# A change to a kernel

A Trainium2 kernel in Tile for eight cores. Each change is traced through the code before it is run; then its result is given, and at the end why.

## The inputs

From the reference program:

~~~python
kernel_name = 'mk_hybrid_d1_jaxref_r8_0824bc'
~~~

The reference program's inputs, by name, type and shape, before any split over the cores:

~~~text
L0_attn_a_x: bfloat16 [1, 1024, 512]
L0_attn_a_wq: bfloat16 [512, 512]
L0_attn_a_wk: bfloat16 [512, 512]
L0_attn_a_wv: bfloat16 [512, 512]
L0_attn_a_wo: bfloat16 [512, 512]
L0_attn_b_Wq: bfloat16 [4096, 512]
L0_attn_b_Wk: bfloat16 [1024, 512]
L0_attn_b_Wv: bfloat16 [1024, 512]
L0_attn_b_Wo: bfloat16 [512, 4096]
L0_attn_b_q_norm_w: bfloat16 [128]
L0_attn_b_k_norm_w: bfloat16 [128]
L0_ffn_W_base: bfloat16 [512, 512]
L0_ffn_b_base: bfloat16 [512]
L0_ffn_W_router: bfloat16 [8, 512]
L0_ffn_lora_A: bfloat16 [8, 16, 512]
L0_ffn_lora_B: bfloat16 [8, 512, 16]
~~~

## The kernel

This version passes the check below. Parts that the changes do not touch are left out, as marked.

~~~python
import math
import ml_dtypes
import numpy as np
import concourse.bass as bass
from concourse import mybir
BF = mybir.dt.bfloat16
F32 = mybir.dt.float32
AF = mybir.ActivationFunctionType
AX = mybir.AxisListType
OP = mybir.AluOpType
G8 = [list(range(8))]
ALL = ("core_a", "core_b", "hbm")
NEG = -1e30
def input_shard_spec():
    return {
        "L0_attn_a_wq": (ALL, None),
        "L0_attn_a_wk": (ALL, None),
        "L0_attn_a_wv": (ALL, None),
        "L0_attn_b_Wq": (ALL, None),
        "L0_attn_b_Wk": (ALL, None),
        "L0_attn_b_Wv": (ALL, None),
        "L0_attn_b_Wo": (None, ALL),
    }
def _tables():
    t = np.arange(1024, dtype=np.float64).reshape(8, 128).T
    trig = np.concatenate([np.cos(t), np.sin(t)], axis=1).astype(np.float32)
    u = np.arange(1024)[None, :] - 896 - np.arange(128)[:, None]
    rel = np.where(u <= 0, -u.astype(np.float32), np.float32(-NEG)).astype(np.float32)
    d = np.arange(1024)[None, :] - np.arange(128)[:, None]
    relk = np.where(d >= 0, -d.astype(np.float32), np.float32(NEG)).astype(np.float32)
    start = 2 ** (-(2 ** (-(math.log2(32) - 3))))
    sl = np.array([start * start**i for i in range(32)], dtype=np.float32)
    slopes = np.broadcast_to(sl.reshape(8, 1, 4), (8, 128, 4)).copy()
    i = np.arange(128)
    mask_q = np.where(i[None, :] <= i[:, None], 0.0, NEG).astype(np.float32)
    packed = np.concatenate([np.eye(128, dtype=np.float32), mask_q, mask_q.T, (i[:, None] <= i[None, :]).astype(np.float32)], axis=1).astype(ml_dtypes.bfloat16)
    return trig, rel, relk, slopes, packed
def kernel(tc, ins, outs):
    nc = tc.nc
# ... lines 40 to 44 left out
    slopes_d = nc.inline_tensor(slopes_np, name="slopes")
    packed_d = nc.inline_tensor(packed_np, name="packed")
    from contextlib import ExitStack
    with ExitStack() as es:
        es.enter_context(tc.manual_schedule(engines={mybir.EngineType.SP}))
        cst = es.enter_context(tc.sbuf_pool(name="cst", bufs=1))
        wrk = es.enter_context(tc.sbuf_pool(name="wrk", bufs=2))
        phase = {}
        def open_psum(name, nbig, nmid, nmisc):
            if phase:
                phase["es"].close()
            phase["es"] = ExitStack()
            phase["ps"] = phase["es"].enter_context(tc.psum_pool(name=name, bufs=1))
            phase["n"] = (nbig, nmid, nmisc)
            phase["id"] = name
            es.push(lambda *a, e=phase["es"]: e.close() if phase.get("es") is e else None)
        def big():
            return phase["ps"].tile([128, 1024], F32, name="big" + phase["id"], tag="big", bufs=phase["n"][0])
        def mid(shape, dt):
            return phase["ps"].tile(shape, dt, name="mid" + phase["id"], tag="mid", bufs=phase["n"][1])
        def misc(shape, dt):
            return phase["ps"].tile(shape, dt, name="misc" + phase["id"], tag="misc", bufs=phase["n"][2])
        open_psum("pa", 1, 3, 3)
        x_in = ins["L0_attn_a_x"][0]
        xn = cst.tile([128, 8, 512], BF, name="xn")
        packb = cst.tile([128, 512], BF, name="packb")
        wqk = cst.tile([128, 512], BF, name="wqk")
        wv = cst.tile([64, 512], BF, name="wv")
        trig = cst.tile([128, 2, 8], F32, name="trig_s")
        nc.sync.dma_start(out=xn[:, 0, :], in_=x_in[0:128])
        nc.scalar.dma_start(out=packb[:], in_=packed_d[:, :])
        nc.sync.dma_start(out=wqk[0:64], in_=ins["L0_attn_a_wq"][:, :])
        nc.scalar.dma_start(out=wqk[64:128], in_=ins["L0_attn_a_wk"][:, :])
        nc.sync.dma_start(out=wv[:], in_=ins["L0_attn_a_wv"][:, :])
        nc.scalar.dma_start(out=trig[:].rearrange("p a b -> p (a b)"), in_=trig_d[:, :])
        nc.sync.dma_start(out=xn[:, 1, :], in_=x_in[128:256])
        nc.sync.dma_start(out=xn[:, 2:4, :], in_=x_in[256:512].rearrange("(j p) c -> p j c", p=128))
        nc.sync.dma_start(out=xn[:, 4:8, :], in_=x_in[512:1024].rearrange("(j p) c -> p j c", p=128))
        xT = cst.tile([128, 4, 1024], BF, name="xT")
        for c in range(4):
            nc.sync.dma_start_transpose(out=xT[:, c, 512:1024], in_=x_in[512:1024, 128 * c:128 * c + 128])
        def weight_T(name, src, rows=512):
            t = cst.tile([128, 4, rows], BF, name=name)
            for c in range(4):
                nc.sync.dma_start_transpose(out=t[:, c, :], in_=src[:, 128 * c:128 * c + 128])
            return t
        relk = cst.tile([128, 1024], F32, name="relk_s")
        nc.sync.dma_start(out=relk[:], in_=relk_d[:, :])
        pid = nc.sync.partition_id()
        slope = cst.tile([128, 4], F32, name="slope")
        nc.sync.dma_start(out=slope[:], in_=slopes_d[bass.ds(pid, 1), :, :].rearrange("o p f -> (o p) f"))
        woT = weight_T("woT", ins["L0_attn_a_wo"])
        wbT = weight_T("wbT", ins["L0_ffn_W_base"])
        wqT = weight_T("wqT", ins["L0_attn_b_Wq"])
        wobT = weight_T("wobT", ins["L0_attn_b_Wo"])
        la_n = cst.tile([128, 512], BF, name="la_n")
        nc.sync.dma_start(out=la_n[:], in_=ins["L0_ffn_lora_A"][:, :, :].rearrange("e r d -> (e r) d"))
        wr_n = cst.tile([8, 512], BF, name="wr_n")
        nc.sync.dma_start(out=wr_n[:], in_=ins["L0_ffn_W_router"][:, :])
        lb_n = cst.tile([128, 8, 4, 16], BF, name="lb_n")
        nc.sync.dma_start(out=lb_n[:].rearrange("p e a r -> p (e a) r"), in_=ins["L0_ffn_lora_B"][:, :, :].rearrange("e (a p) r -> p (e a) r", p=128))
        wkv_n = cst.tile([128, 2, 512], BF, name="wkv_n")
        nc.sync.dma_start(out=wkv_n[:, 0, :], in_=ins["L0_attn_b_Wk"][:, :])
        nc.sync.dma_start(out=wkv_n[:, 1, :], in_=ins["L0_attn_b_Wv"][:, :])
        bb = cst.tile([1, 512], BF, name="bb")
        nc.sync.dma_start(out=bb[:], in_=ins["L0_ffn_b_base"][:].unsqueeze(0))
        nw = cst.tile([128, 2], BF, name="nw")
        nc.sync.dma_start(out=nw[:, 0:1], in_=ins["L0_attn_b_q_norm_w"][:].unsqueeze(1))
        nc.sync.dma_start(out=nw[:, 1:2], in_=ins["L0_attn_b_k_norm_w"][:].unsqueeze(1))
        rel = cst.tile([128, 1024], F32, name="rel_s")
        nc.sync.dma_start(out=rel[:], in_=rel_d[:, :])
        XR = cst.tile([128, 512], BF, name="XR")
        x_rows = x_in.rearrange("(j r p) f -> r j p f", j=8, r=8)[bass.ds(pid, 1)]
        for j in range(8):
            nc.sync.dma_start(out=XR[16 * j:16 * j + 16], in_=x_rows[0, j])
        ident = packb[:, 0:128]
        mask_q = packb[:, 128:256]
        mask_k = packb[:, 256:384]
        tri = packb[:, 384:512]
        mhalf = cst.tile([128, 8], F32, name="mhalf")
        nc.vector.memset(mhalf[:], -0.5)
        phalf = cst.tile([128, 4], F32, name="phalf")
        nc.vector.memset(phalf[:], 0.5)
        ones = cst.tile([128, 128], BF, name="ones")
        nc.vector.memset(ones[:], 1.0)
        wsc = cst.tile([128, 1], F32, name="wsc")
        nc.vector.memset(wsc[0:64], 0.25)
        nc.vector.memset(wsc[64:128], 1.0)
        mask_k4 = cst.tile([128, 4, 128], BF, name="mask_k4")
        stage = cst.tile([128, 8, 640], BF, name="stage")
        vaug = cst.tile([128, 8, 4, 17], BF, name="vaug")
# ... lines 136 to 138 left out
        nc.vector.memset(kst[:, 0:5, :, 16], 1.0)
        nc.gpsimd.memset(stage[:, 5:8, :], 0.0)
        nc.gpsimd.memset(kst[:, 5:8, :, 16], 1.0)
        nc.gpsimd.memset(vaug[:], 1.0)
        def evict(dst, src, eng):
            if eng == "a":
                nc.scalar.copy(dst, src)
            else:
                nc.vector.tensor_copy(dst, src)
        def transpose4(dst, src_of, eng, rows=128, n=4):
            pt = misc([128, n, 128], BF)
            for i in range(n):
                nc.tensor.transpose(pt[:, i, 0:rows], src_of(i), ident[0:rows, 0:rows])
            evict(dst, pt[:, :, 0:rows], eng)
        def merge_lists(*lists):
            items = []
            for n, (steps, lo, hi) in enumerate(lists):
                for i, f in enumerate(steps):
                    items.append((lo + (hi - lo) * (i + 0.5) / len(steps), n, i, f))
            items.sort(key=lambda e: e[:3])
            return [e[3] for e in items]
        def run(steps):
            for f in steps:
                f()
        wsum = cst.tile([128, 2], F32, name="wsum")
        wscr = cst.tile([64, 512], BF, name="wscr")
        wng = cst.tile([128, 2], F32, name="wng")
        wqk_c = cst.tile([128, 512], BF, name="wqk_c")
        wv_c = cst.tile([64, 512], BF, name="wv_c")
        wqkvT = cst.tile([128, 4, 192], BF, name="wqkvT")
        FAST = 4
        rst = cst.tile([128, 8], F32, name="rst")
        cs8 = cst.tile([128, 8, 2], F32, name="cs8")
        KT = cst.tile([128, 1024], BF, name="KT")
        Qz = cst.tile([128, 8, 4, 128], BF, name="Qz")
        sums_a = cst.tile([128, 8, 4], F32, name="sums_a")
        Oa = cst.tile([128, 8, 64], BF, name="Oa")
        R1 = cst.tile([128, 8, 64], BF, name="R1")
        ve8 = cst.tile([128, 8], F32, name="ve8")
        def stats(j):
            st = wrk.tile([128, 6], F32, name="bnst", tag="bnst")
            mv = wrk.tile([128, 2], F32, name="bnmv", tag="bnmv")
            nc.vector.bn_stats(st[:], xn[:, j, :])
            nc.vector.bn_aggr(mv[:], st[:])
            nc.vector.tensor_scalar(ve8[:, j:j + 1], mv[:, 1:2], 1e-5, None, OP.add)
        def rstds(j0, j1):
            nc.gpsimd.tensor_tensor(rst[:, j0:j1], ve8[:, j0:j1], mhalf[:, 0:j1 - j0], OP.pow)
            return nc.vector.tensor_mul(cs8[:, j0:j1, :].rearrange("p j i -> p i j"), trig[:, :, j0:j1], rst[:, j0:j1].unsqueeze(1).to_broadcast([128, 2, j1 - j0]))
        def xpose(j, eng):
            transpose4(xT[:, :, 128 * j:128 * j + 128], lambda i: xn[:, j, 128 * i:128 * i + 128], eng)
        proj_act = [None]
        def proj(j):
# ... lines 191 to 193 left out
            A = wrk.tile([128, 8, 8, 2], F32, name="ropeA", tag="ropeA", bufs=3)
            B = wrk.tile([128, 8, 8, 2], F32, name="ropeB", tag="ropeB", bufs=3)
# ... lines 196 to 202 left out
        def flip_k(j):
            pt = misc([128, 128], BF)
            nc.tensor.transpose(pt[:], stage[:, j, 512:640], ident)
            nc.vector.tensor_copy(KT[:, 128 * j:128 * j + 128], pt[:])
        def flip_q(j):
            pt = misc([128, 4, 128], BF)
            for h in range(4):
                nc.tensor.transpose(pt[:, h, :], stage[:, j, 128 * h:128 * h + 128], ident)
            nc.vector.tensor_copy(Qz[:, j], pt[:])
        n2q = cst.tile([128, 4, 4], F32, name="n2q")
        n2k = cst.tile([128, 8, 4], F32, name="n2k")
        k2 = cst.tile([128, 4], BF, name="k2")
        km = cst.tile([4, 1], F32, name="km")
        dg = cst.tile([4, 4], F32, name="dg")
        onesf = cst.tile([4, 128], F32, name="onesf")
        nc.vector.memset(onesf[:], 1.0)
        c2 = cst.tile([128, 4, 4], F32, name="c2")
        cb = cst.tile([128, 4, 4], F32, name="cb")
        def norms_k(j0, j1):
            n = j1 - j0
            sq = wrk.tile([128, n, 4, 16], BF, name="sqk", tag="sqk")
            nc.vector.tensor_tensor(sq[:], kst[:, j0:j1, :, 0:16], kst[:, j0:j1, :, 0:16], OP.mult)
            nc.vector.reduce_sum(n2k[:, j0:j1, :], sq[:], axis=AX.X)
        def norms_q(j):
            sq = wrk.tile([128, 4, 16], BF, name="sqq", tag="sqq")
            nc.vector.tensor_tensor(sq[:], qst[:, j, :, 0:16], qst[:, j, :, 0:16], OP.mult)
            nc.vector.reduce_sum(n2q[:, j - 4, :], sq[:], axis=AX.X)
            nc.vector.tensor_scalar(n2q[:, j - 4, :], n2q[:, j - 4, :], 1e-12, None, OP.add)
            pool_last[0] = nc.gpsimd.tensor_tensor(c2[:, j - 4, :], n2q[:, j - 4, :], phalf[:], OP.pow)
        def kmax():
            nc.vector.reduce_max(k2[:], n2k[:].rearrange("p j h -> p h j"), axis=AX.X)
            pt = misc([4, 128], BF)
            nc.tensor.transpose(pt[:], k2[:], ident)
            nc.vector.reduce_max(km[:], pt[:], axis=AX.X)
            nc.vector.tensor_scalar(km[:], km[:], 1.0404, 1e-12, OP.mult, OP.add)
            pool_last[0] = nc.gpsimd.tensor_tensor(kmr[:], km[:], phalf[0:4, 0:1], OP.pow)
        sc3 = cst.tile([128, 3, 4, 4], F32, name="sc3")
        smx = cst.tile([128, 4, 4], F32, name="smx")
        def samples_a():
            for n, kk in enumerate((kst[:, 4:8, :, 0:16], kst[:, 0:1, :, 0:16].to_broadcast([128, 4, 4, 16]), kst[:, 1:2, :, 0:16].to_broadcast([128, 4, 4, 16]))):
                sq = wrk.tile([128, 4, 4, 16], BF, name="sqs", tag="sqs", bufs=2)
                nc.vector.tensor_tensor(sq[:], qst[:, 4:8, :, 0:16], kk, OP.mult)
                nc.vector.reduce_sum(sc3[:, n], sq[:], axis=AX.X)
            nc.vector.tensor_tensor(smx[:], sc3[:, 0], sc3[:, 1], OP.max)
            nc.vector.tensor_tensor(smx[:], smx[:], sc3[:, 2], OP.max)
        pool_last = [None]
        kmr = cst.tile([4, 1], F32, name="kmr")
        def bound_a():
            nc.vector.tensor_scalar(dg[:], ident[0:4, 0:4], kmr[:], None, OP.mult)
            kb = misc([128, 4], F32)
            nc.tensor.matmul(kb[:], lhsT=onesf[:], rhs=dg[:], start=True, stop=True)
            nc.vector.tensor_tensor(cb[:], c2[:], kb[:].unsqueeze(1).to_broadcast([128, 4, 4]), OP.mult)
            nc.vector.tensor_scalar(qst[:, 4:8, :, 16], cb[:], -1.0, 74.0, OP.mult, OP.add)
        def max_pass_a(j):
            n = (j + 1) * 128
            steps = []
            def pair(hp):
                S = big()
                for i in range(2):
                    nc.tensor.matmul(S[:, 512 * i:512 * i + n], lhsT=Qz[:, j, hp + i, :], rhs=KT[:, 0:n], start=True, stop=True)
                    nc.tensor.matmul(S[:, 512 * i + n - 128:512 * i + n], lhsT=ident, rhs=mask_q, start=False, stop=True, skip_group_check=True)
                nc.vector.reduce_max(qst[:, j, hp:hp + 2, 16], S[:].rearrange("p (a b) -> p a b", a=2)[:, :, 0:n], axis=AX.X, negate=True)
            def single(h):
                S = big()
                nc.tensor.matmul(S[:, 512:n], lhsT=Qz[:, j, h, :], rhs=KT[:, 512:n], start=True, stop=True)
                nc.tensor.matmul(S[:, n - 128:n], lhsT=ident, rhs=mask_q, start=False, stop=True, skip_group_check=True)
                nc.tensor.matmul(S[:, 0:512], lhsT=Qz[:, j, h, :], rhs=KT[:, 0:512], start=True, stop=True)
                nc.vector.reduce_max(qst[:, j, h, 16:17], S[:, 0:n], axis=AX.X, negate=True)
# ... lines 271 to 279 left out
        def exp_pass_a(j, exact):
            box = {}
            def group(kb):
                if "PT" not in box:
                    box["PT"] = wrk.tile([128, 8, 4, 128], BF, name="PTa", tag="PT")
                PT = box["PT"]
                S = mid([128, 4, 128], F32)
                last_pe[0] = nc.tensor.matmul(S[:].rearrange("p a b -> p (a b)"), lhsT=KT[:, 128 * kb:128 * kb + 128], rhs=Qz[:, j].rearrange("p a b -> p (a b)"), start=True, stop=True)
                if kb == j and exact:
                    nc.tensor.matmul(S[:].rearrange("p a b -> p (a b)"), lhsT=ident, rhs=mask_k4[:].rearrange("p a b -> p (a b)"), start=False, stop=True, skip_group_check=True)
                last_act[0] = nc.scalar.activation(PT[:, kb], S[:], AF.Exp)
                if kb == j and not exact:
                    last_dve[0] = nc.vector.scalar_tensor_tensor(PT[:, kb], PT[:, kb], 3e38, tri.unsqueeze(1).to_broadcast([128, 4, 128]), OP.min, OP.mult)
            def pv(hs):
                if hs[0] == 0:
                    box["O"] = misc([128, 4, 17], F32)
                O = box["O"]
                for h in hs:
                    for kb in range(j + 1):
                        nc.tensor.matmul(O[:, h, :], lhsT=box["PT"][:, kb, h, :], rhs=vaug[:, kb, h, :], start=kb == 0, stop=kb == j)
            def norm():
                O = box["O"]
                nc.vector.tensor_scalar(sums_a[:, j, :], O[:, :, 16], 1e-37, None, OP.max)
                rec = wrk.tile([128, 4], F32, name="reca", tag="reca")
                nc.vector.reciprocal(rec[:], sums_a[:, j, :])
                nc.vector.tensor_mul(Oa[:, j, :].rearrange("p (h d) -> p h d", h=4), O[:, :, 0:16], rec[:].unsqueeze(2).to_broadcast([128, 4, 16]))
# ... lines 306 to 341 left out
        xs = {}
        tl = {}
# ... lines 344 to 371 left out
        decay = cst.tile([128, 8, 4, 128], BF, name="decay")
        def make_decay(h):
            nc.scalar.activation(decay[:, :, h, :], relk[:].rearrange("p (a b) -> p a b", a=8), AF.Exp, scale=slope[:, h:h + 1])
# ... lines 375 to 384 left out
        smin = cst.tile([128, 1], F32, name="smin")
        nc.vector.tensor_reduce(smin[:], smx[:].rearrange("p a b -> p (a b)"), axis=AX.X, op=OP.min)
        sbad = cst.tile([128, 1], BF, name="sbad")
# ... lines 388 to 390 left out
        flag_a = cst.tile([1, 1], mybir.dt.int32, name="flag_a")
# ... lines 392 to 407 left out
        flip_q(3)
        run(merge_lists((xs[3], 0.0, 1.0), (tl[2] + [lambda: flip_q(7)], 0.1, 0.9)))
        run(merge_lists((xs[6], 0.0, 1.0), (tl[3], 0.1, 0.9)))
        fx = [last_pe[0].ins, last_dve[0].ins]
        arT = cst.tile([128, 4, 136], BF, name="arT")
        lbc = cst.tile([128, 4, 8, 16], BF, name="lbc")
        lbT = cst.tile([128, 512], BF, name="lbT")
        wkvT = cst.tile([128, 4, 256], BF, name="wkvT")
        bbc = cst.tile([128, 512], F32, name="bbc")
        wqk_s = cst.tile([128, 1], F32, name="wqk_s")
        def prep_bbc():
            bbp = misc([128, 512], F32)
            nc.tensor.matmul(bbp[:], lhsT=ones[0:1, :], rhs=bb[:], start=True, stop=True)
            nc.vector.tensor_copy(bbc[:], bbp[:])
        def prep_w():
            nc.vector.tensor_mul(wqk_s[:], nw[:, 0:1], nw[:, 1:2])
            nc.vector.tensor_scalar(wqk_s[:], wqk_s[:], 1.0 / math.sqrt(128.0), None, OP.mult)
        prep = [
            lambda: transpose4(arT[:, :, 0:128], lambda i: la_n[:, 128 * i:128 * i + 128], "v"),
            lambda: transpose4(arT[:, :, 128:136], lambda i: wr_n[:, 128 * i:128 * i + 128], "v", rows=8),
            lambda: nc.vector.tensor_copy(lbc[:], lb_n[:].rearrange("p e a r -> p a e r")),
            lambda: transpose4(lbT[:].rearrange("p (a b) -> p a b", a=4), lambda i: lbc[:, i].rearrange("p e r -> p (e r)"), "v"),
            lambda: transpose4(wkvT[:, :, 0:128], lambda c: wkv_n[:, 0, 128 * c:128 * c + 128], "v"),
            lambda: transpose4(wkvT[:, :, 128:256], lambda c: wkv_n[:, 1, 128 * c:128 * c + 128], "v"),
            prep_bbc,
            prep_w,
        ]
        guard = [woT, wbT, wqT, wobT]
        gscr = cst.tile([128, 4], BF, name="gscr")
        with tc.issue_after(nc.gpsimd.tensor_copy(gscr[:], Oa[:, 4, 0:4]).ins):
            for i, t in enumerate(guard):
                nc.gpsimd.tensor_copy(R1[:, 0, 4 * i:4 * i + 4], t[:, :, 0])
        with tc.collective(replica_groups=G8, shared_outs=[R1[:]], sems=1) as cc:
            tot = 0
            def send(j):
                return cc.remote_dma_broadcast_einops(R1[16 * j:16 * j + 16], Oa[:, j, :], remote_sem=cc.sems[0], rearrange="R (S p) f -> S p R f")
            for j in range(6):
                tot += send(j)
            with tc.issue_after(fx[0]), tc.issue_after(fx[1]):
                run(merge_lists((xs[7], 0.0, 1.0), (tl[6], 0.1, 0.7), (prep, 0.3, 0.95)))
            tot += send(6)
            run(tl[7])
            last_act_fence = last_act[0].ins
            tot += send(7)
            cc.wait_inc(cc.sems[0], tot, acquire=[R1[:]])
        open_psum("pb", 2, 2, 2)
        def centre(x, sm, out):
            mn = wrk.tile([128, 1], F32, name="mn", tag="mn")
            nc.vector.tensor_scalar(mn[:], sm[:], -1.0 / 512, None, OP.mult)
            scr = wrk.tile([128, 512], BF, name="scr", tag="scr")
            vs = wrk.tile([128, 1], F32, name="vs", tag="vs")
            nc.scalar.activation(scr[:], x[:], AF.Square, bias=mn[:], accum_out=vs[:])
            if out is not None:
                nc.vector.tensor_scalar(out[:], x[:], mn[:], None, OP.add)
            ve = wrk.tile([128, 1], F32, name="ve", tag="ve")
            nc.vector.tensor_scalar(ve[:], vs[:], 1.0 / 512, 1e-5, OP.mult, OP.add)
            rs = wrk.tile([128, 1], F32, name="rs", tag="rs")
            nc.gpsimd.tensor_tensor(rs[:], ve[:], mhalf[:, 0:1], OP.pow)
            return mn, rs
        def flip4(dst, src):
            for i, eng in ((0, "v"), (2, "a")):
                pt = misc([128, 2, 128], BF)
                for k in range(2):
                    nc.tensor.transpose(pt[:, k, :], src[:, 128 * (i + k):128 * (i + k) + 128], ident)
                evict(dst[:, i:i + 2, :], pt[:], eng)
        def ffn(x, sm, dst, dsum):
            xc = wrk.tile([128, 512], BF, name="xc", tag="xh")
            mn = wrk.tile([128, 1], F32, name="mn", tag="mn")
            nc.vector.tensor_scalar(mn[:], sm[:], -1.0 / 512, None, OP.mult)
            nc.vector.tensor_scalar(xc[:], x[:], mn[:], None, OP.add)
            scr = wrk.tile([128, 512], BF, name="scr", tag="scr")
            vs = wrk.tile([128, 1], F32, name="vs", tag="vs")
            nc.scalar.activation(scr[:], x[:], AF.Square, bias=mn[:], accum_out=vs[:])
            xcT = wrk.tile([128, 4, 128], BF, name="xcT", tag="xcT")
            flip4(xcT[:], xc)
            ve = wrk.tile([128, 1], F32, name="ve", tag="ve")
            nc.vector.tensor_scalar(ve[:], vs[:], 1.0 / 512, 1e-5, OP.mult, OP.add)
            rs = wrk.tile([128, 1], F32, name="rs", tag="rs")
            nc.gpsimd.tensor_tensor(rs[:], ve[:], mhalf[:, 0:1], OP.pow)
            xb = wrk.tile([128, 512], F32, name="xb", tag="xb")
# ... lines 488 to 494 left out
            mx = wrk.tile([128, 8], F32, name="mx", tag="mx")
            nc.vector.max(mx[:], hr[:, 128:136])
            ts = wrk.tile([128, 1], F32, name="ts", tag="ts")
            nc.vector.scalar_tensor_tensor(ts[:], mx[:, 0:1], mx[:, 1:2], rs[:], OP.add, OP.mult)
            nb = wrk.tile([128, 1], F32, name="nb", tag="nb")
            nc.vector.tensor_scalar(nb[:], ts[:], -0.5, None, OP.mult)
            th = wrk.tile([128, 8], F32, name="th", tag="th")
            nc.scalar.activation(th[:], hr[:, 128:136], AF.Tanh, scale=rs[:], bias=nb[:])
            sel = wrk.tile([128, 8], F32, name="sel", tag="sel")
            nc.vector.tensor_scalar(sel[:], hr[:, 128:136], mx[:, 1:2], None, OP.is_ge)
            gate = wrk.tile([128, 8], F32, name="gate", tag="gate")
            nc.vector.scalar_tensor_tensor(gate[:], th[:], 1.0, sel[:], OP.add, OP.mult)
            hg = wrk.tile([128, 8, 16], BF, name="hg", tag="hg")
            nc.vector.tensor_mul(hg[:], hr[:, 0:128].rearrange("p (e r) -> p e r", e=8), gate[:].unsqueeze(2).to_broadcast([128, 8, 16]))
            hT = wrk.tile([128, 1, 128], BF, name="hT", tag="hT")
# ... lines 510 to 515 left out
        aT = cst.tile([128, 4, 128], BF, name="aT")
        R1f = R1[:].rearrange("p a b -> p (a b)")
        flip4(aT[:], R1f)
        y = mid([128, 512], F32)
        for c in range(4):
            nc.tensor.matmul(y[:], lhsT=aT[:, c, :], rhs=woT[:, c, :], start=c == 0, stop=c == 3)
        x1 = cst.tile([128, 512], F32, name="x1")
        sm1 = cst.tile([128, 1], F32, name="sm1")
        nc.vector.scalar_tensor_tensor(x1[:], y[:], 1.0, XR[:], OP.mult, OP.add, accum_out=sm1[:])
        x2 = cst.tile([128, 512], F32, name="x2")
        sm2 = cst.tile([128, 1], F32, name="sm2")
        ffn(x1, sm1, x2[:], sm2[:])
        pay2 = cst.tile([128, 4, 128], BF, name="pay2")
        mn, rs = centre(x2, sm2, None)
        xh = wrk.tile([128, 512], BF, name="xh", tag="xh")
        nc.vector.tensor_scalar(xh[:], x2[:], mn[:], rs[:], OP.add, OP.mult)
        flip4(pay2[:], xh)
        XT = cst.tile([128, 8, 512], BF, name="XT")
        with tc.collective(replica_groups=G8, shared_outs=[XT[:]], sems=1) as cc:
            n = cc.remote_dma_broadcast_einops(XT[:], pay2[:].rearrange("p a b -> p (a b)"), remote_sem=cc.sems[0], repeat="R p f -> S p R f")
            cc.wait_inc(cc.sems[0], n, acquire=[XT[:]])
        XTv = XT[:].rearrange("c r (k j p) -> c k j r p", k=4, j=8)
        QB = cst.tile([128, 8, 4, 128], BF, name="QB")
        KB = cst.tile([128, 1024], BF, name="KB")
        VB = cst.tile([128, 8, 129], BF, name="VB")
        Ob = cst.tile([128, 8, 512], BF, name="Ob")
        R3 = cst.tile([128, 8, 512], BF, name="R3")
        km2 = cst.tile([128, 8], F32, name="km2")
        kbd = cst.tile([128, 8], F32, name="kbd")
        shift = cst.tile([128, 8], F32, name="shift")
        gate_b = cst.tile([128, 1], F32, name="gate_b")
        flag = cst.tile([1, 1], mybir.dt.int32, name="flag")
        nc.gpsimd.memset(VB[:, :, 128:129], 1.0)
        nc.gpsimd.memset(Ob[:, 7, :], 0.0)
        def project_b(j):
            box = {}
            def gather():
                xj = wrk.tile([128, 4, 128], BF, name="xj", tag="xj")
                (nc.vector if j == 0 else nc.gpsimd).tensor_copy(xj[:].rearrange("c k (r p) -> c k r p", r=8), XTv[:, :, j])
                box["xj"] = xj
            def mm():
                xj = box["xj"]
                pq = big()
                box["pq"] = pq
                for c in range(4):
                    nc.tensor.matmul(pq[:, 0:512], lhsT=xj[:, c, :], rhs=wqT[:, c, :], start=c == 0, stop=c == 3)
                for c in range(4):
                    nc.tensor.matmul(pq[:, 512:768], lhsT=xj[:, c, :], rhs=wkvT[:, c, :], start=c == 0, stop=c == 3)
            def stats():
                pq = box["pq"]
                sq = wrk.tile([128, 5, 128], F32, name="sq", tag="sq")
                nc.scalar.activation(sq[:].rearrange("p a b -> p (a b)"), pq[:, 0:640], AF.Square)
                nc.scalar.copy(VB[:, j, 0:128], pq[:, 640:768])
                ss = wrk.tile([128, 5], F32, name="ss", tag="ss")
                nc.vector.reduce_sum(ss[:], sq[:], axis=AX.X)
                nc.vector.tensor_scalar(ss[:], ss[:], 1.0 / 128.0, 1e-6, OP.mult, OP.add)
                ri = wrk.tile([128, 5], F32, name="ri", tag="ri")
                nc.gpsimd.tensor_tensor(ri[:], ss[:], mhalf[:, 0:5], OP.pow)
                box["ri"] = ri
            def scale():
                qk = wrk.tile([128, 5, 128], BF, name="qkn", tag="qkn")
                nc.vector.tensor_mul(qk[:], box["pq"][:, 0:640].rearrange("p (a b) -> p a b", a=5), box["ri"][:].unsqueeze(2).to_broadcast([128, 5, 128]))
                box["qk"] = qk
            def flip():
                qk = box["qk"]
                pt = misc([128, 5, 128], BF)
                for i in (4, 0, 1, 2, 3):
                    nc.tensor.transpose(pt[:, i, :], qk[:, i, :], ident)
                nc.vector.tensor_scalar(KB[:, 128 * j:128 * j + 128], pt[:, 4, :], wqk_s[:], None, OP.mult)
                nc.scalar.copy(QB[:, j], pt[:, 0:4, :])
                sk = wrk.tile([128, 128], BF, name="sk", tag="sk")
                nc.scalar.activation(sk[:], KB[:, 128 * j:128 * j + 128], AF.Square)
                box["sk"] = sk
            def bound():
                kn = misc([128, 128], F32)
                nc.tensor.matmul(kn[:], lhsT=ones[:], rhs=box["sk"][:], start=True, stop=True)
                nc.vector.reduce_max(km2[:, j:j + 1], kn[:], axis=AX.X)
                cm = wrk.tile([128, 1], F32, name="cm", tag="cm")
                nc.vector.reduce_max(cm[:], km2[:, 0:j + 1], axis=AX.X)
                nc.vector.tensor_scalar(cm[:], cm[:], 1.0201 * 128.0, 1e-12, OP.mult, OP.max)
                nc.gpsimd.tensor_tensor(kbd[:, j:j + 1], cm[:], phalf[:, 0:1], OP.pow)
                nc.vector.tensor_scalar(shift[:, j:j + 1], kbd[:, j:j + 1], -1.0, 76.0, OP.mult, OP.add)
            return [gather, mm, stats, scale, flip, bound]
        def attend_b(j):
            box = {}
            def group(kb):
                if "PT" not in box:
                    box["PT"] = wrk.tile([128, 8, 4, 128], BF, name="PTb", tag="PT")
                PT = box["PT"]
                S = mid([128, 512], F32)
                nc.tensor.matmul(S[:], lhsT=KB[:, 128 * kb:128 * kb + 128], rhs=QB[:, j].rearrange("p h q -> p (h q)"), start=True, stop=True)
                E = wrk.tile([128, 512], BF, name="Eb", tag="Eb", bufs=4)
                nc.scalar.activation(E[:], S[:], AF.Exp, bias=shift[:, j:j + 1])
                nc.vector.tensor_tensor(PT[:, kb].rearrange("p h q -> p (h q)"), E[:], decay[:, j - kb].rearrange("p h q -> p (h q)"), OP.mult)
            def pv(hs):
                if hs[0] == 0:
                    box["O"] = big()
                O = box["O"]
                for h in hs:
                    o = 512 * (h // 2) + 129 * (h % 2)
                    for kb in range(j + 1):
                        nc.tensor.matmul(O[:, o:o + 129], lhsT=box["PT"][:, kb, h, :], rhs=VB[:, kb, :], start=kb == 0, stop=kb == j)
            def norm():
                Ov = box["O"][:].rearrange("p (a c) -> p a c", a=2)[:, :, 0:258].rearrange("p a (b d) -> p a b d", b=2)
                sm = wrk.tile([128, 2, 2], F32, name="smb", tag="smb")
                nc.vector.tensor_scalar(sm[:], Ov[:, :, :, 128], 1e-37, None, OP.max)
                rec = wrk.tile([128, 2, 2], F32, name="recb", tag="recb")
                nc.vector.reciprocal(rec[:], sm[:])
                on = wrk.tile([128, 2, 2, 128], BF, name="on", tag="on")
                nc.vector.tensor_mul(on[:], Ov[:, :, :, 0:128], rec[:].unsqueeze(3).to_broadcast([128, 2, 2, 128]))
                box["on"] = on
            def flip():
                oT = wrk.tile([128, 4, 128], BF, name="oT", tag="oT")
                on = box["on"]
                transpose4(oT[:], lambda i: on[:, i // 2, i % 2, :], "v")
                box["oT"] = oT
            def outp():
                yb = misc([128, 512], F32)
                for h in range(4):
                    nc.tensor.matmul(yb[:], lhsT=box["oT"][:, h, :], rhs=wobT[:, h, :], start=h == 0, stop=h == 3)
                if j < 7:
                    nc.scalar.copy(Ob[:, j, :], yb[:])
                else:
                    nc.vector.scalar_tensor_tensor(Ob[:, j, :], yb[:], gate_b[:], Ob[:, j, :], OP.mult, OP.add)
            return [(lambda kb=kb: group(kb)) for kb in range(j + 1)], [lambda: pv([0, 1]), lambda: pv([2, 3]), norm, flip, outp]
        def attend_b_exact(j):
            n = (j + 1) * 128
            tabs = wrk.tile([128, 1024], F32, name="tabx", tag="tabx", bufs=1)
            O = big()
            sums = wrk.tile([128, 4], F32, name="sums", tag="sums")
            for h in range(4):
                S = big()
                for k0 in range(0, n, 512):
                    k1 = min(k0 + 512, n)
                    nc.tensor.matmul(S[:, k0:k1], lhsT=QB[:, j, h, :], rhs=KB[:, k0:k1], start=True, stop=True)
                nc.vector.tensor_scalar(tabs[:, 0:n], rel[:, 1024 - n:1024], slope[:, h:h + 1], -1.0, OP.mult, OP.mult)
                sb = wrk.tile([128, 1024], F32, name="sbx", tag="sbx", bufs=1)
                nm = wrk.tile([128, 1], F32, name="nmx", tag="nmx")
                nc.vector.tensor_tensor_reduce(sb[:, 0:n], S[:, 0:n], tabs[:, 0:n], 1.0, -3e38, OP.add, OP.max, accum_out=nm[:])
                nc.vector.tensor_scalar(nm[:], nm[:], -1.0, None, OP.mult)
                P = wrk.tile([128, 1024], BF, name="Px", tag="Px", bufs=1)
                nc.scalar.activation(P[:, 0:n], sb[:, 0:n], AF.Exp, bias=nm[:], accum_out=sums[:, h:h + 1])
                pt = misc([128, 8, 128], BF)
                for kb in range(j + 1):
                    nc.tensor.transpose(pt[:, kb, :], P[:, 128 * kb:128 * kb + 128], ident)
                PT = wrk.tile([128, 8, 128], BF, name="PTx", tag="PTx", bufs=1)
                nc.scalar.copy(PT[:, 0:j + 1, :], pt[:, 0:j + 1, :])
                for kb in range(j + 1):
                    nc.tensor.matmul(O[:, 128 * h:128 * h + 128], lhsT=PT[:, kb, :], rhs=VB[:, kb, 0:128], start=kb == 0, stop=kb == j)
            rec = wrk.tile([128, 4], F32, name="recx", tag="recx")
            nc.vector.reciprocal(rec[:], sums[:])
            on = wrk.tile([128, 4, 128], BF, name="onx", tag="onx", bufs=1)
            nc.vector.tensor_mul(on[:], O[:, 0:512].rearrange("p (h d) -> p h d", h=4), rec[:].unsqueeze(2).to_broadcast([128, 4, 128]))
            oT = wrk.tile([128, 4, 128], BF, name="oTx", tag="oTx", bufs=1)
            transpose4(oT[:], lambda i: on[:, i, :], "v")
            yb = misc([128, 512], F32)
            for h in range(4):
                nc.tensor.matmul(yb[:], lhsT=oT[:, h, :], rhs=wobT[:, h, :], start=h == 0, stop=h == 3)
            nc.scalar.copy(Ob[:, j, :], yb[:])
        pb = [project_b(j) for j in range(8)]
        ab = [attend_b(j) for j in range(8)]
        pb[0][0]()
        pb[1][0]()
        for i in range(12):
            steps = []
            for d, k in ((0, (1, 2)), (1, (3,)), (2, (4,)), (3, (5,))):
                if 0 <= i - d < 8:
                    steps.append([pb[i - d][n] for n in k])
            if 2 <= i + 2 < 8 and i + 2 > 1:
                pb[i + 2][0]()
            fill = []
            if i == 5:
                fill = ab[0][0]
            elif i == 6:
                fill = ab[1][0] + ab[0][1]
            elif i == 7:
                fill = ab[2][0] + ab[1][1]
            elif i == 8:
                fill = ab[3][0] + ab[2][1]
            run(merge_lists((sum(steps, []), 0.0, 1.0), (fill, 0.1, 1.1)) if steps or fill else [])
        for j in range(4, 7):
            run(merge_lists((ab[j][0], 0.0, 1.0), (ab[j - 1][1], 0.15, 0.95)))
        tail = ab[6][1]
        nc.vector.tensor_scalar(gate_b[:], kbd[:, 7:8], 74.0, None, OP.is_le)
        nc.vector.tensor_scalar(flag[:], kbd[0:1, 7:8], 74.0, None, OP.is_gt)
        xs, tl = ab[7]
        run(merge_lists((xs[0:4], 0.0, 1.0), (tail, 0.05, 0.9)))
        bad = nc.values_load(flag[0:1, 0:1], min_val=0, max_val=1)
        with tc.If(bad > 0):
            for j in range(8):
                attend_b_exact(j)
        with tc.collective(replica_groups=G8, shared_outs=[R3[:]], sems=1) as cc:
            tot = 0
            for j in range(7):
                tot += cc.remote_dma_broadcast_einops(R3[16 * j:16 * j + 16], Ob[:, j, :], remote_sem=cc.sems[0], rearrange="R (S p) f -> S p R f")
            for f in xs[4:] + tl:
                f()
            tot += cc.remote_dma_broadcast_einops(R3[112:128], Ob[:, 7, :], remote_sem=cc.sems[0], rearrange="R (S p) f -> S p R f")
            cc.wait_inc(cc.sems[0], tot, acquire=[R3[:]])
        y = mid([128, 512], F32)
        for r in range(8):
            nc.tensor.matmul(y[:], lhsT=ident, rhs=R3[:, r, :], start=r == 0, stop=r == 7)
        x3 = cst.tile([128, 512], F32, name="x3")
        sm3 = cst.tile([128, 1], F32, name="sm3")
        nc.vector.scalar_tensor_tensor(x3[:], y[:], 1.0, x2[:], OP.mult, OP.add, accum_out=sm3[:])
        x4 = cst.tile([128, 512], BF, name="x4")
        ffn(x3, sm3, x4[:], None)
        RF = XT
        with tc.collective(replica_groups=G8, shared_outs=[RF[:]], sems=1) as cc:
            n = cc.remote_dma_broadcast_einops(RF[:], x4[:], remote_sem=cc.sems[0], repeat="R p f -> S p R f")
            cc.wait_inc(cc.sems[0], n, acquire=[RF[:]])
        ov = out[0].rearrange("(j r p) f -> j p r f", j=8, r=8)
        for j in range(8):
            nc.sync.dma_start(out=ov[j], in_=RF[16 * j:16 * j + 16])
~~~

## The check

Each version is built for the chip and then run in the instruction-level simulator with its race detector on. The run must end, and the outputs must be finite and agree with the reference within bounds. A version can fail by a data race, a semaphore race, a deadlock, NaN or inf, wrong values, a read of memory that it has not written, or a refusal by the build. The simulator fills memory that was never written with NaN and refuses most reads of bytes that still belong to an earlier tile. Tile gives a tile its slot at its first write; tiles of one tag take their slots in the order in which the code first writes them, while other ready work may be reordered; a deadlock over slots is found when the kernel is built. The race detector takes semaphore waits and drains, with what follows from them, as order. Queue order serves between TensorE's matmuls and transposes, except in the row-tile case below; on another engine it does not order a compute instruction's write after an earlier compute instruction's read, whatever the distance. It also counts as data races, when nothing orders them, two engines on one PSUM bank and 32-partition quadrant, reads included; two matmuls from different row tiles of one tiling mode into one bank and quadrant; and two Pool instructions in which different Q7 cores both read or both write the same 16 partitions, the cores being counted from each operand's start partition. A wait on an engine's compute instruction covers its earlier compute instructions. Most reads of SBUF or PSUM bytes last written under another tensor's name are refused, padding included.

## Change 1, to the kernel above

~~~diff
--- before.py
+++ after.py
@@ -33,7 +33,9 @@
     slopes = np.broadcast_to(sl.reshape(8, 1, 4), (8, 128, 4)).copy()
     i = np.arange(128)
     mask_q = np.where(i[None, :] <= i[:, None], 0.0, NEG).astype(np.float32)
-    packed = np.concatenate([np.eye(128, dtype=np.float32), mask_q, mask_q.T, (i[:, None] <= i[None, :]).astype(np.float32)], axis=1).astype(ml_dtypes.bfloat16)
+    bsel = np.zeros((128, 240), dtype=np.float32)
+    bsel[i, 112 + i % 16] = 1.0
+    packed = np.concatenate([np.eye(128, dtype=np.float32), mask_q, mask_q.T, (i[:, None] <= i[None, :]).astype(np.float32), bsel], axis=1).astype(ml_dtypes.bfloat16)
     return trig, rel, relk, slopes, packed
 def kernel(tc, ins, outs):
     nc = tc.nc
@@ -67,12 +69,12 @@
         open_psum("pa", 1, 3, 3)
         x_in = ins["L0_attn_a_x"][0]
         xn = cst.tile([128, 8, 512], BF, name="xn")
-        packb = cst.tile([128, 512], BF, name="packb")
+        packb = cst.tile([128, 752], BF, name="packb")
         wqk = cst.tile([128, 512], BF, name="wqk")
         wv = cst.tile([64, 512], BF, name="wv")
         trig = cst.tile([128, 2, 8], F32, name="trig_s")
         nc.sync.dma_start(out=xn[:, 0, :], in_=x_in[0:128])
-        nc.scalar.dma_start(out=packb[:], in_=packed_d[:, :])
+        nc.scalar.dma_start(out=packb[:, 0:512], in_=packed_d[:, 0:512])
         nc.sync.dma_start(out=wqk[0:64], in_=ins["L0_attn_a_wq"][:, :])
         nc.scalar.dma_start(out=wqk[64:128], in_=ins["L0_attn_a_wk"][:, :])
         nc.sync.dma_start(out=wv[:], in_=ins["L0_attn_a_wv"][:, :])
@@ -97,6 +99,7 @@
         wbT = weight_T("wbT", ins["L0_ffn_W_base"])
         wqT = weight_T("wqT", ins["L0_attn_b_Wq"])
         wobT = weight_T("wobT", ins["L0_attn_b_Wo"])
+        nc.sync.dma_start(out=packb[:, 512:752], in_=packed_d[:, 512:752])
         la_n = cst.tile([128, 512], BF, name="la_n")
         nc.sync.dma_start(out=la_n[:], in_=ins["L0_ffn_lora_A"][:, :, :].rearrange("e r d -> (e r) d"))
         wr_n = cst.tile([8, 512], BF, name="wr_n")
@@ -121,6 +124,7 @@
         mask_q = packb[:, 128:256]
         mask_k = packb[:, 256:384]
         tri = packb[:, 384:512]
+        bsel = packb[:, 512:752]
         mhalf = cst.tile([128, 8], F32, name="mhalf")
         nc.vector.memset(mhalf[:], -0.5)
         phalf = cst.tile([128, 4], F32, name="phalf")
@@ -436,7 +440,7 @@
         gscr = cst.tile([128, 4], BF, name="gscr")
         with tc.issue_after(nc.gpsimd.tensor_copy(gscr[:], Oa[:, 4, 0:4]).ins):
             for i, t in enumerate(guard):
-                nc.gpsimd.tensor_copy(R1[:, 0, 4 * i:4 * i + 4], t[:, :, 0])
+                guard_last = nc.gpsimd.tensor_copy(R1[:, 0, 4 * i:4 * i + 4], t[:, :, 0])
         with tc.collective(replica_groups=G8, shared_outs=[R1[:]], sems=1) as cc:
             tot = 0
             def send(j):
@@ -450,7 +454,7 @@
             last_act_fence = last_act[0].ins
             tot += send(7)
             cc.wait_inc(cc.sems[0], tot, acquire=[R1[:]])
-        open_psum("pb", 2, 2, 2)
+        open_psum("pb", 1, 3, 3)
         def centre(x, sm, out):
             mn = wrk.tile([128, 1], F32, name="mn", tag="mn")
             nc.vector.tensor_scalar(mn[:], sm[:], -1.0 / 512, None, OP.mult)
@@ -546,35 +550,37 @@
         gate_b = cst.tile([128, 1], F32, name="gate_b")
         flag = cst.tile([1, 1], mybir.dt.int32, name="flag")
         nc.gpsimd.memset(VB[:, :, 128:129], 1.0)
-        nc.gpsimd.memset(Ob[:, 7, :], 0.0)
+        with tc.issue_after(guard_last.ins):
+            nc.gpsimd.memset(Ob[:], 0.0)
         def project_b(j):
             box = {}
-            def gather():
-                xj = wrk.tile([128, 4, 128], BF, name="xj", tag="xj")
-                (nc.vector if j == 0 else nc.gpsimd).tensor_copy(xj[:].rearrange("c k (r p) -> c k r p", r=8), XTv[:, :, j])
-                box["xj"] = xj
             def mm():
-                xj = box["xj"]
-                pq = big()
-                box["pq"] = pq
+                xj = wrk.tile([128, 4, 128], BF, name="xj", tag="xj", bufs=3)
+                nc.vector.tensor_copy(xj[:].rearrange("c k (r p) -> c k r p", r=8), XTv[:, :, j])
+                kv = misc([128, 256], F32)
                 for c in range(4):
-                    nc.tensor.matmul(pq[:, 0:512], lhsT=xj[:, c, :], rhs=wqT[:, c, :], start=c == 0, stop=c == 3)
+                    nc.tensor.matmul(kv[:], lhsT=xj[:, c, :], rhs=wkvT[:, c, :], start=c == 0, stop=c == 3)
+                q = mid([128, 512], F32)
                 for c in range(4):
-                    nc.tensor.matmul(pq[:, 512:768], lhsT=xj[:, c, :], rhs=wkvT[:, c, :], start=c == 0, stop=c == 3)
+                    nc.tensor.matmul(q[:], lhsT=xj[:, c, :], rhs=wqT[:, c, :], start=c == 0, stop=c == 3)
+                box["q"], box["kv"] = q, kv
             def stats():
-                pq = box["pq"]
-                sq = wrk.tile([128, 5, 128], F32, name="sq", tag="sq")
-                nc.scalar.activation(sq[:].rearrange("p a b -> p (a b)"), pq[:, 0:640], AF.Square)
-                nc.scalar.copy(VB[:, j, 0:128], pq[:, 640:768])
+                q, kv = box["q"], box["kv"]
                 ss = wrk.tile([128, 5], F32, name="ss", tag="ss")
-                nc.vector.reduce_sum(ss[:], sq[:], axis=AX.X)
+                sk1 = wrk.tile([128, 128], BF, name="sk1", tag="sk1")
+                nc.scalar.activation(sk1[:], kv[:, 0:128], AF.Square, accum_out=ss[:, 4:5])
+                nc.scalar.copy(VB[:, j, 0:128], kv[:, 128:256])
+                sq = wrk.tile([128, 4, 128], F32, name="sq", tag="sq")
+                nc.scalar.activation(sq[:].rearrange("p a b -> p (a b)"), q[:], AF.Square)
+                nc.vector.reduce_sum(ss[:, 0:4], sq[:], axis=AX.X)
                 nc.vector.tensor_scalar(ss[:], ss[:], 1.0 / 128.0, 1e-6, OP.mult, OP.add)
                 ri = wrk.tile([128, 5], F32, name="ri", tag="ri")
                 nc.gpsimd.tensor_tensor(ri[:], ss[:], mhalf[:, 0:5], OP.pow)
                 box["ri"] = ri
             def scale():
                 qk = wrk.tile([128, 5, 128], BF, name="qkn", tag="qkn")
-                nc.vector.tensor_mul(qk[:], box["pq"][:, 0:640].rearrange("p (a b) -> p a b", a=5), box["ri"][:].unsqueeze(2).to_broadcast([128, 5, 128]))
+                nc.scalar.activation(qk[:, 4, :], box["kv"][:, 0:128], AF.Copy, scale=box["ri"][:, 4:5])
+                nc.vector.tensor_mul(qk[:, 0:4, :], box["q"][:].rearrange("p (a b) -> p a b", a=4), box["ri"][:, 0:4].unsqueeze(2).to_broadcast([128, 4, 128]))
                 box["qk"] = qk
             def flip():
                 qk = box["qk"]
@@ -584,7 +590,7 @@
                 nc.vector.tensor_scalar(KB[:, 128 * j:128 * j + 128], pt[:, 4, :], wqk_s[:], None, OP.mult)
                 nc.scalar.copy(QB[:, j], pt[:, 0:4, :])
                 sk = wrk.tile([128, 128], BF, name="sk", tag="sk")
-                nc.scalar.activation(sk[:], KB[:, 128 * j:128 * j + 128], AF.Square)
+                nc.gpsimd.tensor_tensor(sk[:], KB[:, 128 * j:128 * j + 128], KB[:, 128 * j:128 * j + 128], OP.mult)
                 box["sk"] = sk
             def bound():
                 kn = misc([128, 128], F32)
@@ -595,7 +601,7 @@
                 nc.vector.tensor_scalar(cm[:], cm[:], 1.0201 * 128.0, 1e-12, OP.mult, OP.max)
                 nc.gpsimd.tensor_tensor(kbd[:, j:j + 1], cm[:], phalf[:, 0:1], OP.pow)
                 nc.vector.tensor_scalar(shift[:, j:j + 1], kbd[:, j:j + 1], -1.0, 76.0, OP.mult, OP.add)
-            return [gather, mm, stats, scale, flip, bound]
+            return [mm, stats, scale, flip, bound]
         def attend_b(j):
             box = {}
             def group(kb):
@@ -627,21 +633,18 @@
             def flip():
                 oT = wrk.tile([128, 4, 128], BF, name="oT", tag="oT")
                 on = box["on"]
-                transpose4(oT[:], lambda i: on[:, i // 2, i % 2, :], "v")
+                transpose4(oT[:], lambda i: on[:, i // 2, i % 2, :], "a")
                 box["oT"] = oT
             def outp():
                 yb = misc([128, 512], F32)
                 for h in range(4):
                     nc.tensor.matmul(yb[:], lhsT=box["oT"][:, h, :], rhs=wobT[:, h, :], start=h == 0, stop=h == 3)
-                if j < 7:
-                    nc.scalar.copy(Ob[:, j, :], yb[:])
-                else:
-                    nc.vector.scalar_tensor_tensor(Ob[:, j, :], yb[:], gate_b[:], Ob[:, j, :], OP.mult, OP.add)
+                nc.vector.scalar_tensor_tensor(Ob[:, j, :], yb[:], gate_b[:], Ob[:, j, :], OP.mult, OP.add)
             return [(lambda kb=kb: group(kb)) for kb in range(j + 1)], [lambda: pv([0, 1]), lambda: pv([2, 3]), norm, flip, outp]
         def attend_b_exact(j):
             n = (j + 1) * 128
             tabs = wrk.tile([128, 1024], F32, name="tabx", tag="tabx", bufs=1)
-            O = big()
+            O = mid([128, 512], F32)
             sums = wrk.tile([128, 4], F32, name="sums", tag="sums")
             for h in range(4):
                 S = big()
@@ -674,47 +677,50 @@
             nc.scalar.copy(Ob[:, j, :], yb[:])
         pb = [project_b(j) for j in range(8)]
         ab = [attend_b(j) for j in range(8)]
-        pb[0][0]()
-        pb[1][0]()
-        for i in range(12):
+        for i in range(11):
             steps = []
-            for d, k in ((0, (1, 2)), (1, (3,)), (2, (4,)), (3, (5,))):
+            for d, k in ((0, (0, 1)), (1, (2,)), (2, (3,)), (3, (4,))):
                 if 0 <= i - d < 8:
-                    steps.append([pb[i - d][n] for n in k])
-            if 2 <= i + 2 < 8 and i + 2 > 1:
-                pb[i + 2][0]()
+                    steps += [pb[i - d][n] for n in k]
             fill = []
-            if i == 5:
-                fill = ab[0][0]
-            elif i == 6:
-                fill = ab[1][0] + ab[0][1]
-            elif i == 7:
-                fill = ab[2][0] + ab[1][1]
-            elif i == 8:
-                fill = ab[3][0] + ab[2][1]
-            run(merge_lists((sum(steps, []), 0.0, 1.0), (fill, 0.1, 1.1)) if steps or fill else [])
-        for j in range(4, 7):
-            run(merge_lists((ab[j][0], 0.0, 1.0), (ab[j - 1][1], 0.15, 0.95)))
-        tail = ab[6][1]
+            if i == 8:
+                fill = ab[1][0]
+            elif i == 9:
+                fill = ab[2][0] + ab[1][1][0:2]
+            run(merge_lists((steps, 0.0, 1.0), (fill, 0.1, 1.1)))
         nc.vector.tensor_scalar(gate_b[:], kbd[:, 7:8], 74.0, None, OP.is_le)
         nc.vector.tensor_scalar(flag[:], kbd[0:1, 7:8], 74.0, None, OP.is_gt)
-        xs, tl = ab[7]
-        run(merge_lists((xs[0:4], 0.0, 1.0), (tail, 0.05, 0.9)))
         bad = nc.values_load(flag[0:1, 0:1], min_val=0, max_val=1)
         with tc.If(bad > 0):
             for j in range(8):
                 attend_b_exact(j)
-        with tc.collective(replica_groups=G8, shared_outs=[R3[:]], sems=1) as cc:
+        order = [1, 2, 3, 7, 6, 5, 4, 0]
+        y = None
+        with tc.collective(replica_groups=G8, shared_outs=[R3[:]], sems=2) as cc:
+            def send3(j, k):
+                return cc.remote_dma_broadcast_einops(R3[:, j, :], Ob[:, j, :], remote_sem=cc.sems[k], rearrange="R (S p) f -> S (R p) f")
             tot = 0
-            for j in range(7):
-                tot += cc.remote_dma_broadcast_einops(R3[16 * j:16 * j + 16], Ob[:, j, :], remote_sem=cc.sems[0], rearrange="R (S p) f -> S p R f")
-            for f in xs[4:] + tl:
-                f()
-            tot += cc.remote_dma_broadcast_einops(R3[112:128], Ob[:, 7, :], remote_sem=cc.sems[0], rearrange="R (S p) f -> S p R f")
-            cc.wait_inc(cc.sems[0], tot, acquire=[R3[:]])
-        y = mid([128, 512], F32)
-        for r in range(8):
-            nc.tensor.matmul(y[:], lhsT=ident, rhs=R3[:, r, :], start=r == 0, stop=r == 7)
+            prev = ab[1][1][2:]
+            pj = 1
+            for j in order[1:]:
+                cur = ab[j][0] if j != 2 else []
+                tails = ab[2][1] if j == 2 else []
+                if j == 2:
+                    run(prev)
+                    tot += send3(1, 0)
+                    prev, pj = ab[2][1], 2
+                    continue
+                run(merge_lists((cur, 0.0, 1.0), (prev, 0.1, 0.9)))
+                tot += send3(pj, 0)
+                prev, pj = ab[j][1], j
+            run(prev)
+            n2 = send3(pj, 1)
+            cc.wait_inc(cc.sems[0], tot, acquire=[R3[:, 1:8, :]])
+            y = mid([128, 512], F32)
+            for j in range(1, 8):
+                nc.tensor.matmul(y[:], lhsT=bsel[:, 112 - 16 * j:240 - 16 * j], rhs=R3[:, j, :], start=j == 1, stop=False)
+            cc.wait_inc(cc.sems[1], n2, acquire=[R3[:, 0, :]])
+        nc.tensor.matmul(y[:], lhsT=bsel[:, 112:240], rhs=R3[:, 0, :], start=False, stop=True)
         x3 = cst.tile([128, 512], F32, name="x3")
         sm3 = cst.tile([128, 1], F32, name="sm3")
         nc.vector.scalar_tensor_tensor(x3[:], y[:], 1.0, x2[:], OP.mult, OP.add, accum_out=sm3[:])
~~~

### Trace

1. Hunks in diff order.
- `_tables`: adds `bsel` [128, 240]; `packed` grows from 512 to 752 columns.
- `packb` becomes [128, 752]; its load splits into columns 0:512 (ACT queue) and 512:752 (SP queue, after `wobT`). A view `bsel` is added.
- `guard_last` names the last guard copy.
- `open_psum("pb", 1, 3, 3)`: one `big`, three `mid`, three `misc`.
- `Ob` memset covers all eight blocks, behind `guard_last`.
- `project_b`: `gather` folds into `mm`; `pq` becomes `kv` (misc) and `q` (mid); new `sk1`; K is scaled on ScalarE; `sk` moves to Pool.
- `attend_b`: flip eviction moves to ScalarE; `outp` always gates and adds.
- `attend_b_exact`: `O` moves from `big` to `mid`; `S` stays `big`.
- Driver: 11 trips, new fills, eight tails around and after the `If`, new send layout, two semaphores, `bsel` matmuls.

2. Is `bsel` loaded and indexed correctly? Row i has its one at column 112 + i%16. For block j the slice starts at 112-16j, so the output row is 16j + i%16. j=1 uses 96:224, j=4 uses 48:176, j=7 uses 0:128, j=0 uses 112:240. All lie inside 240, and `packb[:, 512:752]` is written under its own name long before these reads.

3. Does the send layout agree? "R (S p) f -> S (R p) f" puts sender R's 16 rows at partitions 16R..16R+15 of `R3[:, j, :]`. The matmul sums over R at fixed p and places the result on row 16j+p. The old form put (j, p) on partitions and R in the free dimension, then summed R with `ident`. The sums are the same. `start=j == 1` writes all 128 rows, zeros included, and later blocks accumulate across the same bank. No other group enters y's bank between them, because y holds its mid slot.

4. PSUM size: `big` is 4096 bytes, two banks; 2 + 3 + 3 = 8 banks, exactly the eight the Trainium skill's PSUM page gives. The largest misc tile is [128, 8, 128] BF at 2048 bytes, one bank.

5. Do projection tiles block each other? Trip 0 runs mm0 and stats0. Trip 4 runs mm4, stats4, scale3, flip2, bound1: `kv3` and `kv4` are live, leaving one misc slot, which flip2's `pt` takes after scale3 has freed `kv3`. bound1's `kn` then finds a slot. `q3` and `q4` use two of three mids. Trip 7 is the same; trip 8 holds only `q7` until scale7, with ab[1]'s S tiles in the other slots. Trip 10 runs bound7 alone. No cycle here.

6. New operands. `accum_out=ss[:, 4:5]` and the reduce into `ss[:, 0:4]` fill all five columns before the `tensor_scalar`. Pool's `sk` multiply reads `KB` in SBUF only, at partition 0, so each Q7 core keeps its own partitions. The ACT copy with a [128,1] `scale` is the scale operand that the ScalarE page describes. `outp` reads one PSUM input and `Ob` in SBUF. Each Ob block is zeroed first, unless the exact branch overwrote it, in which case `gate_b` is 0 and the add keeps the exact value. Data flow holds.

7. Data used by fills: ab[1] at trip 8 needs `shift[:, 1]` from bound1 at trip 4; ab[2] at trip 9 needs bound2 from trip 5. ab[7] comes after bound7 at trip 10. PT slots: PT1 and PT2 take both; PT3 needs PT1, whose readers (the two pv steps) run at trip 9. PT7 needs PT2, freed by ab[2]'s pv merged with ab[3]. These close.

8. The single `big` slot. Trip 9 runs `ab[2][0] + ab[1][1][0:2]`. The two pv steps execute `box["O"] = big()` and write it, so O1 owns the only slot. Who reads it last? `norm` of block 1, held in `prev = ab[1][1][2:]`. Its `run(prev)` stands inside the collective, after `with tc.If(bad > 0)`. So O1 is live across the `If`.

9. What does the `If` body ask for? `attend_b_exact(0)`: `O = mid([128, 512], F32)`, then for h=0 `S = big()`, first written by the QK matmul. This write needs the slot of O1. The release of O1 depends on all its accessors, norm1 among them, and norm1 is traced after the block. The branch not being taken at run time does not help: slots are assigned at build time for both paths.

10. Could norm1 be issued before the block? It reads O1 and writes only `sm`, `rec` and `on`, so no data ties it to the `If`. Instructions outside cannot be interleaved with those inside; it would have to move wholly ahead of the `If`. Ready work may be reordered, and the printed lines do not say whether that extends across a control-flow block. If it does not, S waits on norm1, norm1 waits behind the block, and the block waits on S: a cycle. The old code held no `big` across the `If`: ab[6]'s whole tail ran before it, and ab[7] had only done `xs[0:4]`, which leaves a PT tile but no live PSUM tile. PT does not matter inside the block, as that uses `PTx`. So the new split tail brings a hazard that the old order lacked.

11. Other slots across the `If`: mid S tiles of ab[1] and ab[2] are all read by their activations before it; misc is free after bound7. Of the PSUM tiles, only O1 is held. Inside, exact's `O` (mid) is freed at `nc.vector.tensor_mul(on[:], ...)`, so the body itself needs one big at a time, which would fit with an empty slot.

12. After the `If`: j=2 runs norm1, flip1, outp1, send 1. j=3 merges ab[3] groups with tail 2; then 7, 6, 5, 4, 0, each sending the preceding block. Semaphore 0 gets blocks 1, 2, 3, 7, 6, 5, 4: seven sends summed in `tot`. Semaphore 1 gets block 0 alone, `n2`. Each wait is for the full total of its own semaphore, so no partial count satisfies it ambiguously.

13. May block 0 land while PE reads the others? `acquire=[R3[:, 1:8, :]]` covers bytes disjoint from `R3[:, 0, :]`, and the last matmul stands after the second wait. No race follows.

14. Weighing. Arithmetic, layout, semaphores and PSUM size close. The open fault is the `big` slot held by O1 over a block whose body allocates `big` with one buffer. It turns on norm1 being hoisted over the `If`; with blocks kept in program order the cycle is certain at build. The forecast is a slot deadlock, with a real chance of a pass if the scheduler moves norm1 ahead.

Verdict before the run: it deadlocks (chance of passing: 42 in 100).

### Result

The version passed the check.

## Why change 1 passed

A near version was refused by the build:

~~~text
AssertionError: matmul: the stationary operand (lhsT) lowers to [[4096, 128], [512, 8], [1, 16]], which must be a [K, M] pattern with exactly one free dimension (got 3 dims including the partition dim); slice or rearrange lhsT so its free dims merge (the compiler back end: "RHS AP can only have one free dimension")
~~~

From that version to this one:

~~~diff
--- before.py
+++ after.py
@@ -556,10 +556,12 @@
             box = {}
             def mm():
+                xj = wrk.tile([128, 4, 128], BF, name="xj", tag="xj", bufs=3)
+                nc.vector.tensor_copy(xj[:].rearrange("c k (r p) -> c k r p", r=8), XTv[:, :, j])
                 kv = misc([128, 256], F32)
                 for c in range(4):
-                    nc.tensor.matmul(kv[:], lhsT=XTv[:, c, j], rhs=wkvT[:, c, :], start=c == 0, stop=c == 3)
+                    nc.tensor.matmul(kv[:], lhsT=xj[:, c, :], rhs=wkvT[:, c, :], start=c == 0, stop=c == 3)
                 q = mid([128, 512], F32)
                 for c in range(4):
-                    nc.tensor.matmul(q[:], lhsT=XTv[:, c, j], rhs=wqT[:, c, :], start=c == 0, stop=c == 3)
+                    nc.tensor.matmul(q[:], lhsT=xj[:, c, :], rhs=wqT[:, c, :], start=c == 0, stop=c == 3)
                 box["q"], box["kv"] = q, kv
             def stats():
~~~

The easiest break is in `mm`, whose stationary operand comes from the received data, as it did before the change. `XTv[:, c, j]` steps through `XT` as eight runs of 16, because the senders' blocks lie 512 elements apart. The near version passed it directly as `lhsT`. The builder's message gives the rule: `[[4096, 128], [512, 8], [1, 16]]` has two free dimensions, and the stationary operand may have one. This version keeps `nc.vector.tensor_copy(xj[:].rearrange("c k (r p) -> c k r p", r=8), XTv[:, :, j])`. The copy takes the strided pattern, and `xj[:, c, :]` is then one run of 128. The new slices `bsel[:, 112 - 16 * j:240 - 16 * j]` are also single runs of 128.

The other tight place is the single `big` slot. O1 is written in trip 9, and its last reader, `norm`, is written after `tc.If(bad > 0)`. `norm` reads only O1 and writes `sm`, `rec` and `on`, so nothing in the block feeds it. By the stated rule that other ready work may be reordered, it can issue before the block and free the slot. The pass shows that no cycle arose; that this reordering was the means is likely, since no printed run shows the order.

Sends: block 0 has its own semaphore. Seven broadcasts of 16 make 112 on the first and 16 on the second, so neither wait can be met by the other's increments.

On a chip. No chip run of this version is shown, and a pass in the simulator leaves that open.

The trace in hindsight. The forecast in step 14 went wrong. Step 9 is true as written: the write of S "needs the slot of O1", and norm1 "is traced after the block". Those facts make a cycle only if the order of the code is also the order of issue. Step 10 found that "no data ties it to the `If`", then left the hoist open, and step 14 ranked the cycle first with "the open fault is the `big` slot". The check's own text says that ready work may be reordered. Norm1's inputs are complete after the two `pv` steps, and tags `smb`, `recb` and `on` have free buffers. That pointed to a pass. "Instructions outside cannot be interleaved with those inside" forbids mixing with the block, not issuing wholly before it.

Step 6 lists new operands but omits the reworked matmuls: no step tested `lhsT=xj[:, c, :]` for its free dimensions, or asked why the copy was kept. The counts in steps 4, 5, 7 and 12 hold on a recount. The suspected slot deadlock is not in the passing version.

To carry over. When a one-buffer PSUM tile stays live across an `If`, check whether its last reader depends on anything in the block before calling a cycle. When a gather copy ahead of a matmul is moved or dropped, write out the `lhsT` pattern and count its free dimensions.
